# A change to a kernel

A Trainium2 kernel in raw Bass. Each change is traced through the code before it is run; then its result is given, and at the end why.

## The inputs

From the reference program:

~~~python
kernel_name = 'mk_xattn_ffn_d4_seqx_r4_7d67ff'
~~~

The reference program's inputs, by name, type and shape:

~~~text
x: float32 [8, 256, 256]
ctx_1024: float32 [8, 256, 256]
mask_BxS2_bk0: bool [8, 256]
L0_xattn_rms_scale: float32 [256]
L0_xattn_q_w: float32 [4, 256, 64]
L0_xattn_kv_w: float32 [2, 1, 256, 64]
L0_xattn_out_w: float32 [4, 64, 256]
L0_ffn_Wg: float32 [256, 8]
L0_ffn_W1: float32 [8, 256, 512]
L0_ffn_b1: float32 [8, 512]
L0_ffn_W2: float32 [8, 512, 256]
L0_ffn_b2: float32 [8, 256]
L1_xattn_Wq: float32 [256, 256]
L1_xattn_bq: float32 [256]
L1_xattn_Wk: float32 [256, 256]
L1_xattn_bk: float32 [256]
L1_xattn_Wv: float32 [256, 256]
L1_xattn_bv: float32 [256]
L1_xattn_Wo: float32 [256, 256]
L1_xattn_bo: float32 [256]
L1_ffn_gate_W: float32 [256, 8]
L1_ffn_gate_b: float32 [8]
L1_ffn_W1: float32 [8, 256, 512]
L1_ffn_b1: float32 [8, 512]
L1_ffn_W2: float32 [8, 512, 256]
L1_ffn_b2: float32 [8, 256]
L1_ffn_ln_gamma: float32 [256]
L1_ffn_ln_beta: float32 [256]
L2_xattn_ig_kernel: float32 [768, 4]
L2_xattn_ig_bias: float32 [4]
L2_xattn_fg_kernel: float32 [768, 4]
L2_xattn_fg_bias: float32 [4]
L2_xattn_outnorm_weight: float32 [4, 64]
L2_ffn_W_r: float32 [256, 256]
L2_ffn_W_k: float32 [256, 256]
L2_ffn_W_v: float32 [256, 256]
L2_ffn_mu_r: float32 [256]
L2_ffn_mu_k: float32 [256]
L3_xattn_Wq: float32 [256, 256]
L3_xattn_bq: float32 [256]
L3_xattn_Wk: float32 [256, 256]
L3_xattn_bk: float32 [256]
L3_xattn_Wv: float32 [256, 256]
L3_xattn_bv: float32 [256]
L3_xattn_Wo: float32 [256, 256]
L3_xattn_bo: float32 [256]
L3_ffn_router_w: float32 [8, 256]
L3_ffn_router_b: float32 [8]
L3_ffn_W: float32 [8, 256, 512]
L3_ffn_V: float32 [8, 256, 512]
L3_ffn_W_out: float32 [8, 512, 256]
~~~

## The kernel

This version passes the check below. Parts that the changes do not touch are left out, as marked.

~~~python
from contextlib import ExitStack
import numpy as np
import concourse.bass as bass
from concourse import mybir
F32 = mybir.dt.float32
BF16 = mybir.dt.bfloat16
I32 = mybir.dt.int32
U32 = mybir.dt.uint32
U8 = mybir.dt.uint8
ALU = mybir.AluOpType
ACT = mybir.ActivationFunctionType
AX = mybir.AxisListType
P = 128
B, S, D = 8, 256, 256
TPB = S // P
NT = B * TPB
DC = D // P
LN_EPS = 1e-5
E, H = 8, 512
HC = H // P
R = 128
TILES = 2 * B * S // R + E
CAPACITY = 512
# ... lines 24 to 34 left out
PRIMED = 1
MINUS_ONES = float(np.array([0xBF80BF80], np.uint32).view(np.float32)[0])
def prime(eng, *sems):
    for sem in sems:
        eng.sem_inc(sem, PRIMED)
# ... lines 40 to 45 left out
    def sem(n):
        made.append(nc.alloc_semaphore(name + n))
        return made[-1]
# ... lines 49 to 84 left out
class Chain:
    def __init__(self, eng, sem, base=0):
        self.eng, self.sem, self.base, self.n = eng, sem, base, 0
    def __call__(self, ins):
        self.n += 1
        ins.then_inc(self.sem, 1)
        self.eng.wait_ge(self.sem, self.base + self.n)
def bcast(ap, n):
    return ap.unsqueeze(2).to_broadcast([ap.shape[0], ap.shape[1], n])
def keep_busy(pe, G, bank, n):
    for _ in range(n):
        pe.matmul(bank[:, 0:S], G.const("ident"), G.consts[:, 0:S], start=True, stop=True)
# ... lines 97 to 103 stand in the diff
    BEHIND = 3
    LAST = PAIRS * B
    X, PS, name = G.X, G.PS, layer + "_"
    w, vec, w_landed = G.weights["w_" + layer], G.weights["v_" + layer], G.landed[layer]
    sb = lambda n, shape, dt=F32: ctx.enter_context(nc.sbuf_tensor(name + n, shape, dt))
    sem = lambda n: sems(name + n)
    nbq = sb("nbq", [P, 2 * DC])
    q_scale = sb("q_scale", [P, 2])
    ctxT = sb("ctxT", [P, 2, DC, S])
# ... lines 113 to 124 left out
    arrived_s, summed = sem("arrived"), sem("summed")
# ... lines 126 to 136 left out
    bo_added, added = sem("bo_added"), sem("added")
    bq, bk = vec[:, 0:2 * DC], vec[:, 2 * DC:4 * DC]
    bv, bo = vec[:, 4 * DC:4 * DC + D], vec[:, 4 * DC + D:4 * DC + 2 * D]
    ps_x, ps_q, ps_o, ps_m = PS[0], PS[1], PS[6], PS[7]
# ... lines 141 to 146 stand in the diff
            sync.dma_start(ctxT[:, b % 2, :, :], ctx_t[b].rearrange("(c p) n -> p c n", p=P)).then_inc(ctx_landed[b % 2], 16)
# ... lines 148 to 153 stand in the diff
            if b >= 4:
                rt.root(pool, b - 4)
                rt.normalize(pool, b - 4)
            if b < B:
                pair = slice(TPB * b, TPB * (b + 1))
# ... lines 159 to 172 left out
    def scalar_program(act):
# ... lines 174 to 176 left out
        act.mul(q_scale[:, 1:2], G.const("odd16"), -0.25).then_inc(nbq_ready, 1)
# ... lines 178 to 215 left out
        for u in range(LAST + PAIRS):
# ... lines 217 to 225 left out
                queries(b + 1)
            if s == 2 and b + 1 < B:
                keys(b + 1)
            if s == 4 and b >= 2:
# ... lines 230 to 236 stand in the diff
        def arrive(b, part):
            tiles, pair = (TPB * b, TPB * b + 1), slice(TPB * b, TPB * (b + 1))
            after(vector, arrived_s, arrived[0])
            if part < 2:
                if not incoming:
                    return
                if part == 0:
                    vector.wait_ge(incoming.landed[b % 2], 16 * (b // 2 + 1))
# ... lines 245 to 248 left out
                if part:
                    ins.then_inc(summed, 1)
                    vector.wait_ge(summed, b + 1)
# ... lines 252 to 280 left out
        def maximum(n):
# ... lines 282 to 286 left out
            vector.tensor_reduce(nmax[:, p, :, at], ps_s[n % 2][:, :].rearrange("p (k s) -> p k s", s=S),
                                 AX.X, ALU.min).then_inc(max_ready, 1)
# ... lines 289 to 303 left out
        def add(b):
# ... lines 305 to 307 left out
            vector.tensor_tensor(x, ps_q[:, :].rearrange("p (k d) -> p k d", d=D), x, ALU.add).then_inc(added, 1)
        rt.begin(vector)
        values(0)
        for u in range(LAST + PAIRS):
            b, s = divmod(u, PAIRS)
            if s == 0 and b >= 2:
                vector.wait_ge(added, b - 1)
# ... lines 315 to 335 left out
        vector.wait_ge(added, B)
    def tensor_program(pe):
# ... lines 338 to 351 left out
        def project_k(b):
            pe.wait_ge(ctx_landed[b % 2], 16 * (b // 2 + 1))
            after(pe, q_ready, b + 1 if b else 0)
            project(1, ctxT[:, b % 2, :, :]).then_inc(k_done, 1)
# ... lines 356 to 367 left out
        def project_v(b):
            to = ps_q if b else ps_o
# ... lines 370 to 497 left out
CAP_TILES = B * S // R + 1
REGION = CAP_TILES * R
SPARE = E * REGION
TOKENS = B * S
ROW = D + 8
TOK, TO, SHARE = D, D + 1, D + 2
LATER = 2 * ROW
class Dispatch:
    def __init__(self, nc, G, ctx, sems, name, layer, joint, capacity=None):
        sb = lambda n, shape, dt=F32: ctx.enter_context(nc.sbuf_tensor(name + n, shape, dt))
# ... lines 508 to 513 stand in the diff
        self.var_eps, self.rstd = sb("var_eps", [P, NT]), sb("rstd", [P, NT])
        self.xT = sb("xT", [P, 2, DC, S])
        self.logits, self.best = sb("logits", [P, 2, TPB, E]), sb("best", [P, NT, 8])
        self.best_at = sb("best_at", [P, NT, 8], U32)
        self.expert = sb("expert", [P, NT, 2])
        self.chosen = sb("chosen", [P, 2, TPB, 3, E], BF16)
        self.before, self.ones = sb("before", [P, P], BF16), sb("ones", [P, P], BF16)
        self.rank = sb("rank", [P, TPB, self.W, E])
        self.picked = sb("picked", [P, TPB, 2, E])
        self.src = sb("src", [P, NT, ROW])
        self.running = sb("running", [P, self.W, E])
        self.slot = sb("slot", [P, NT, 2])
        self.slots = sb("slots", [P, NT, 2], U32)
        self.tiles, self.tiles_i = sb("tiles", [P, self.W, E]), sb("tiles_i", [P, self.W, E], I32)
        self.first = sb("first", [P, self.W, E])
        self.bounds = sb("bounds", [P, self.W, 3, E], I32)
        self.chain_s, self.ran = sem("chain"), 0
        self.moments_ready, self.rstd_ready, self.xn_ready = sem("moments_ready"), sem("rstd_ready"), sem("xn_ready")
        self.xT_done, self.xT_ready, self.logits_done = sem("xT_done"), sem("xT_ready"), sem("logits_done")
        self.chosen_ready, self.counted, self.placed = sem("chosen_ready"), sem("counted"), sem("placed")
        self.weight, self.total = sb("weight", [P, 2, TPB, E]), sb("total", [P, TPB])
# ... lines 535 to 540 left out
    def chain(self, vector, ins):
        self.ran += 1
        ins.then_inc(self.chain_s, 1)
        vector.wait_ge(self.chain_s, self.ran)
    def begin(self, vector):
        for k in range(self.W):
            vector.tensor_copy(self.running[:, k, :], self.G.const("region"))
# ... lines 548 to 554 stand in the diff
            ins = vector.bn_stats(self.stats[:, t, :], self.G.X[:, t, :])
        self.chain(vector, ins)
        for t in (TPB * b, TPB * b + 1):
            ins = vector.bn_aggr(self.moments[:, t, :], self.stats[:, t, :])
        self.chain(vector, ins)
        pair = slice(TPB * b, TPB * (b + 1))
# ... lines 561 to 566 left out
    def normalize(self, eng, b):
        eng.wait_ge(self.rstd_ready, b + 1)
# ... lines 569 to 572 left out
    def turn(self, pe, b):
        to = self.turned_in[b % len(self.turned_in)]
# ... lines 575 to 581 left out
    def turned(self, act, b):
        act.wait_ge(self.xT_done, b + 1)
        after(act, self.logits_done, b - 1)
        act.copy(self.xT[:, b % 2, :, :].rearrange("p c s -> p (c s)"),
                 self.turned_in[b % len(self.turned_in)][:, :]).then_inc(self.xT_ready, 1)
# ... lines 587 to 589 left out
        at, n = {"rank": (0, TPB * self.W * E), "total": (64, self.W * E)}[part]
        return self.counts_in[:, at:at + n]
    def route(self, pe, b):
        to = self.small(b, "logits")
        pe.wait_ge(self.xT_ready, b + 1)
# ... lines 595 to 600 left out
    def choose(self, vector, b):
        pair, q = slice(TPB * b, TPB * (b + 1)), b % 2
        vector.wait_ge(self.logits_done, b + 1)
        after(vector, self.counted, b - 1)
        vector.tensor_tensor(self.logits[:, q, :, :], self.small(b, "logits").rearrange("p (t e) -> p t e", e=E),
                             self.bias[:, :].unsqueeze(1).to_broadcast([P, TPB, E]), ALU.add).then_inc(self.logits_read, 1)
        vector.wait_ge(self.logits_read, b + 1)
# ... lines 608 to 614 stand in the diff
        for k in range(TPB):
            ins = vector.max_index(self.best_at[:, TPB * b + k, :], self.best[:, TPB * b + k, :], self.logits[:, q, k, :])
        self.chain(vector, ins)
        self.chain(vector, vector.tensor_copy(self.expert[:, pair, :], self.best_at[:, pair, 0:2]))
        self.chain(vector, vector.tensor_tensor(self.chosen[:, q, :, 0:2, :],
                                                self.G.const("iota").unsqueeze(1).unsqueeze(1).to_broadcast([P, TPB, 2, E]),
# ... lines 621 to 627 left out
    def count(self, pe, b):
        which = slice(2, 3) if self.joint else slice(0, 2)
        of = lambda t: self.chosen[:, b % 2, t, which, :].rearrange("p k e -> p (k e)")
        n = self.W * E
        rank, total = self.small(b, "rank"), self.small(b, "total")
        before, ones = self.before[:, :], self.ones[:, :]
# ... lines 634 to 638 left out
        pe.matmul(total, ones, of(0), start=True, stop=False)
        pe.matmul(total, ones, of(1), start=False, stop=True).then_inc(self.counted, 1)
    def place(self, vector, b):
# ... lines 642 to 648 left out
        vector.tensor_tensor(flat(self.running[:, :, :]), flat(self.running[:, :, :]), self.small(b, "total"),
                             ALU.add).then_inc(self.counts_read, 1)
# ... lines 651 to 653 left out
        self.chain(vector, vector.tensor_tensor(self.picked[:, :, :, :], self.chosen[:, q, :, 0:2, :], rank, ALU.mult))
        self.chain(vector, vector.tensor_reduce(self.slot[:, pair, :], self.picked[:, :, :, :], AX.X, ALU.add))
        if self.joint:
            vector.tensor_copy(self.src[:, pair, TO:TO + 1], self.expert[:, pair, 0:1])
        else:
# ... lines 659 to 666 stand in the diff
    def scatter(self, pool, b):
        pool.wait_ge(self.placed, b + 1)
        for t in (TPB * b, TPB * b + 1):
            for k in range(2):
                rows = self.G.rows[0 if self.joint or k == 0 else 1]
                pool.indirect_dma_start(rows[:, :], bass.IndirectOffsetOnAxis(self.slots[:, t, k:k + 1], 0),
                                        self.src[:, t, :], None).then_inc(self.scattered, 16)
# ... lines 674 to 676 left out
    def rows(self, n):
        rows = self.G.rows[n]
        return rows.rearrange("(n k) d -> n (k d)", k=2) if n else rows
    def bound(self, vector):
        chain = lambda ins: self.chain(vector, ins)
        region = self.G.const("region").unsqueeze(1).to_broadcast([P, self.W, E])
        tiles, first = self.tiles[:, :, :], self.first[:, :, :]
# ... lines 684 to 697 left out
        chain(vector.scalar_tensor_tensor(out=tiles, in0=region, scalar=1.0 / R, in1=first, op0=ALU.mult, op1=ALU.subtract))
        vector.tensor_copy(self.bounds[:, :, 1, :], tiles).then_inc(self.bounds_ready, 1)
    def pad(self, eng, n, pads, experts):
        for e in experts:
            at = eng.value_load(self.bounds[0:1, n, 2, e:e + 1], min_val=0, max_val=SPARE - R)
            eng.dma_start(self.rows(n)[bass.ds(at, R), :], pads[e % 2][:, :]).then_inc(self.padded[n][e], 16)
class Pass:
    def __init__(self, sem, p):
        s = lambda n: sem(f"{n}{p}_")
        self.x_landed, self.xT_done, self.xT_ready = s("x_landed"), s("xT_done"), s("xT_ready")
        self.h_done, self.hT_ready = s("h_done"), [s("hT0_ready"), s("hT1_ready")]
        self.gate_ready, self.gated = s("gate_ready"), s("gated")
# ... lines 710 to 717 stand in the diff
    X, PS = G.X, G.PS
    sb = lambda m, shape, dt=F32: ctx.enter_context(nc.sbuf_tensor(name + m, shape, dt))
    sem = lambda n: sems(name + n)
    up = [[sb(f"up{q}{i}", [P, DC, H]) for i in range(UP)] for q in range(WB)]
    down = [sb(f"down{q}", [P, HC, D]) for q in range(WB)]
    b1, b2 = sb("b1", [P, E, HC]), sb("b2", [P, E, D])
    xt, xT = sb("xt", [P, LATER if BOOST else ROW]), sb("xT", [P, DC, R])
    hT, gate = sb("hT", [P, HC, R]), sb("gate", [P, HC, R]) if GLU else None
    y, z, y2 = sb("y", [P, 2, ROW]), sb("z", [P, 2, D]), sb("y2", [P, D])
# ... lines 727 to 739 stand in the diff
    width = [ROW, LATER]
    pads = [[sb(f"pad{p}{k}", [P, width[p]]) for k in range(2)] for p in range(len(passes))]
    zeroed = sem("zeroed")
    def ends_of(eng, p):
        return [eng.value_load(rt.bounds[0:1, p, 0, e:e + 1], min_val=0, max_val=TILES) for e in range(E)]
# ... lines 745 to 748 left out
    def rows_of(eng, p, e):
        start = eng.value_load(rt.bounds[0:1, p, 1, e:e + 1], min_val=0, max_val=E * CAP_TILES)
        return lambda j: rt.rows(p)[bass.ds(((j + start).with_bounds(min_val=0, max_val=E * CAP_TILES - 1)) * R, R), :]
    def all_stored(eng, at, count):
        pairs = (count + 1) >> 1
# ... lines 754 to 780 stand in the diff
        if biases is not None:
            sync.dma_start(b1[:, :, :].rearrange("p e c -> p (e c)"), biases[0]).then_inc(biases_landed, 16)
            sync.dma_start(b2[:, :, :].rearrange("p e d -> p (e d)"), biases[1]).then_inc(biases_landed, 16)
        if BOOST:
            sync.dma_start(beta[:, :], affine[:, D:2 * D]).then_inc(affine_landed, 16)
# ... lines 786 to 788 left out
        for p, at in enumerate(passes):
# ... lines 790 to 796 left out
            def tiles(e, lo, hi):
                sync.wait_ge(rt.padded[p][e], 16)
                rows = rows_of(sync, p, e) if e else first
                with sync.Fori(lo, hi) as j:
                    sync.wait_ge(at.xT_ready, PRIMED + j)
                    sync.dma_start(xt[:, 0:width[p]], rows(j)).then_inc(at.x_landed, 16)
            count = each_expert(ends, tiles)
            sync.wait_ge(at.xT_ready, PRIMED + count)
            sync.dma_start(xt[:, 0:width[p]], rt.rows(p)[0:R, :]).then_inc(at.x_landed, 16)
            all_stored(sync, at, count)
# ... lines 807 to 816 stand in the diff
        for p, at in enumerate(passes):
            for i, k in enumerate((0, 1, 1)):
                at_row = 2 * TOKENS + (3 + 3 * p + i) * R
                pool.dma_start(G.yout[at_row:at_row + R, :], X[:, 0, :]).then_inc(at.stored[k], 16)
# ... lines 821 to 824 left out
        rt.pad(pool, 0, pads[0], range(5, E))
        pool.wait_ge(rt.bounds_ready, 1)
        if BOOST:
            rt.pad(pool, 1, pads[1], range(E))
# ... lines 829 to 834 stand in the diff
                    x = X[:, TPB * b:TPB * (b + 1), :]
                    pool.tensor_tensor(x, x, beta[:, :].unsqueeze(1).to_broadcast([P, TPB, D]), ALU.add)
            with pool.Fori(0, (count + 1) >> 1) as j:
# ... lines 838 to 848 stand in the diff
            eng.dma_start(up[q][i][:, :, :], weights[i][e].rearrange("(c p) n -> p c n", p=P)).then_inc(weights_landed[q], 16)
# ... lines 850 to 860 stand in the diff
            act.wait_ge(biases_landed, 32)
        act.wait_ge(rt.bounds_ready, 1)
        for p, at in enumerate(passes):
            prime(act, at.gate_ready)
            if not GLU:
                prime(act, at.hT_ready[0])
            ends = ends_of(act, p)
            def expert(e, lo, hi):
                n = E * p + e
                if n + WB - 1 < E * len(passes):
                    if e:
                        act.wait_ge(at.y_done, PRIMED + lo)
                    elif p:
                        act.wait_ge(passes[0].y_done, PRIMED + count)
                    load(act, n + WB - 1)
                with act.Fori(lo, hi) as j:
                    act.wait_ge(at.h_done, PRIMED + 2 * j + 1)
                    if GLU:
                        act.wait_ge(at.gated, PRIMED + j)
                        act.activation(gate[:, :, :].rearrange("p c r -> p (c r)"), ps_h[1][:, :],
                                       ACT.Sigmoid).then_inc(at.gate_ready, 1)
                    else:
                        for m in HALVES[0]:
                            ins = act.activation(hT[:, m, :], ps_h[0][:, m * R:(m + 1) * R], ACT.Relu,
# ... lines 885 to 893 stand in the diff
            lo, _ = CONST["pads"]
            trash, none, beside = (G.consts[:, lo + k:lo + k + 1] for k in range(3))
            tiles = [pad for of in pads for pad in of]
            for pad in tiles:
                ins = vector.memset(pad[:, :], 0.0)
            ins.then_inc(zeroed, 1)
            vector.wait_ge(zeroed, 1)
            for p in range(len(passes)):
                for k in range(2):
                    vector.tensor_scalar(pads[p][k][:, TOK:TOK + 1], trash, float(R * k), None, ALU.add)
                    if BOOST and p == 0:
                        vector.tensor_scalar(pads[p][k][:, TO:TO + 1], beside, float(2 * R * k), None, ALU.add)
# ... lines 906 to 912 left out
        rt.place(vector, B - 1)
        rt.bound(vector)
        shares = Chain(vector, share_s)
# ... lines 916 to 943 stand in the diff
            def xT_of(j):
                vector.wait_ge(at.xT_done, PRIMED + j + 1)
                vector.wait_ge(at.h_done, PRIMED + 2 * j)
                vector.tensor_copy(xT[:, :, :].rearrange("p c r -> p (c r)"), ps_t[:, 0:D]).then_inc(at.xT_ready, 1)
            def marked(j):
                vector.wait_ge(at.x_landed, PRIMED + 16 * j + 16)
                vector.tensor_copy(marks[:, bass.ds(j, 1), :].rearrange("p o k -> p (o k)"), xt[:, TOK:TOK + 4]).then_inc(at.marked, 1)
                if p:
                    based(j)
            def based(j):
                if not isinstance(j, int):
                    vector.wait_ge(at.y_ready, PRIMED + j - 1)
                vector.scalar_tensor_tensor(out=base[:, bass.ds(j % 2, 1), :].rearrange("p o d -> p (o d)"),
                                            in0=xt[:, ROW:ROW + D], scalar=xt[:, SHARE:SHARE + 1], in1=xt[:, 0:D],
# ... lines 958 to 964 stand in the diff
                    if GLU:
                        flat = lambda a: a[:, :, :].rearrange("p c r -> p (c r)")
                        vector.wait_ge(at.gate_ready, PRIMED + j + 1)
                        vector.wait_ge(at.y_done, PRIMED + j)
                        vector.tensor_tensor(flat(hT), ps_h[1][:, :], flat(gate), ALU.mult).then_inc(at.gated, 1)
                        vector.wait_ge(at.gated, PRIMED + j + 1)
                        vector.wait_ge(at.h_done, PRIMED + 2 * j + 2)
                        for i, (m, _) in enumerate(HALVES):
                            part = flat(hT)[:, m * R:(m + 2) * R]
                            vector.tensor_tensor(part, ps_h[0][:, m * R:(m + 2) * R], part, ALU.mult).then_inc(at.hT_ready[i], 1)
                    else:
                        if p:
                            marked(j + 1)
                        vector.wait_ge(at.h_done, PRIMED + 2 * j + 2)
# ... lines 979 to 981 left out
                        ins.then_inc(at.hT_ready[1], 1)
                    if not p:
                        marked(j + 1)
                    xT_of(j + 1)
                    out_to = lambda a: a[:, bass.ds(j % 2, 1), 0:D].rearrange("p o d -> p (o d)")
                    mark = lambda k: marks[:, bass.ds(j, 1), k]
# ... lines 988 to 1001 stand in the diff
                        vector.wait_ge(at.based, PRIMED + j + 1)
                        vector.scalar_tensor_tensor(out=out_to(z), in0=y2[:, :], scalar=mark(3),
                                                    in1=base[:, bass.ds(j % 2, 1), :].rearrange("p o d -> p (o d)"),
                                                    op0=ALU.mult, op1=ALU.add).then_inc(at.y_ready, 1)
                    else:
# ... lines 1007 to 1015 stand in the diff
        keep_busy(pe, G, PS[7], 6)
        rt.turn(pe, B - 1)
        rt.route(pe, B - 1)
        keep_busy(pe, G, PS[7], 2)
        rt.count(pe, B - 1)
        keep_busy(pe, G, PS[7], 22)
        pe.wait_ge(rt.bounds_ready, 1)
        for p, at in enumerate(passes):
            prime(pe, at.xT_done, at.h_done, at.y_done)
            ends = ends_of(pe, p)
            def transposes(j):
                pe.wait_ge(at.x_landed, PRIMED + 16 * j + 16)
                pe.wait_ge(at.xT_ready, PRIMED + j)
                for c in range(DC):
                    to = ps_t[:, c * R:(c + 1) * R]
# ... lines 1031 to 1039 left out
            def expert(e, lo, hi):
# ... lines 1041 to 1043 left out
                with pe.Fori(lo, hi) as j:
                    pe.wait_ge(at.xT_ready, PRIMED + j + 1)
# ... lines 1046 to 1054 left out
                    pe.wait_ge(at.y_ready, PRIMED + j)
                    for i, half in enumerate(HALVES):
                        pe.wait_ge(at.hT_ready[i], PRIMED + j + 1)
# ... lines 1058 to 1062 left out
def shared(nc, ctx, name):
    sems = semaphores(nc, ctx, name)
    return sems, ctx.enter_context(nc.sbuf_tensor(name + "took", [P, NT, 2, D], F32))
class Handed:
    def __init__(self, nc, G, ctx, sems):
        self.yout = G.yout
        self.ring = ctx.enter_context(nc.sbuf_tensor("ring", [P, 2, TPB, 2, D], F32))
        self.share = ctx.enter_context(nc.sbuf_tensor("ring_share", [P, 2, NT], F32))
        self.landed = [sems(f"ring{r}_landed") for r in range(2)]
    def load(self, eng, b):
        rows = self.yout[2 * S * b:2 * S * (b + 1), :].rearrange("(i p k) d -> p i (k d)", i=TPB, k=2)
        eng.dma_start(self.ring[:, b % 2, :, :, :].rearrange("p i k d -> p i (k d)"), rows).then_inc(self.landed[b % 2], 16)
# ... lines 1075 to 1079 left out
def l0(nc, G, a, handed):
    with ExitStack() as ctx:
        sems, took = shared(nc, ctx, "l0_")
        rt = Dispatch(nc, G, ctx, sems, "r0_", "route0", True)
        attend = l0_attention(nc, G, ctx, sems, took, a, rt)
        experts = moe_block(nc, G, ctx, sems, took, "f0_", rt, (a["W1_0"], a["W2_0"]), (a["b1_0"], a["b2_0"]), leaving=handed)
        in_one_block(nc, G.PS, rt, attend, experts)
def l1(nc, G, a, handed):
    with ExitStack() as ctx:
        sems, took = shared(nc, ctx, "l1_")
        rt = Dispatch(nc, G, ctx, sems, "r1_", "route1", False)
        attend = mha_block(nc, G, ctx, sems, took, "mha1", a["ctxT"], rt, handed)
        experts = moe_block(nc, G, ctx, sems, took, "f1_", rt, (a["W1_1"], a["W2_1"]), (a["b1_1"], a["b2_1"]), affine=a["affine1"])
        in_one_block(nc, G.PS, rt, attend, experts)
def l3(nc, G, a):
# ... lines 1095 to 1103 stand in the diff
    HEADS, DH, HALF = 4, 64, 32
    RMS_EPS = 1e-6
    X, PS, name = G.X, G.PS, "a0_"
    sb = lambda n, shape, dt=F32: ctx.enter_context(nc.sbuf_tensor(name + n, shape, dt))
    sem = lambda n: sems(name + n)
    w, wk, wv, gain = (G.weights[n] for n in ("w_att0", "wk_att0", "wv_att0", "gain_att0"))
    context = sb("context", [P, NT, D])
    mask, fill = sb("mask", [P, B, S], U8), sb("fill", [P, B, S], BF16)
    kept = took[:, 8:12, :, :].rearrange("p a i s -> p (a i) s")
    share = sb("share", [P, P], BF16)
# ... lines 1114 to 1127 left out
    chain_s, squares_ready, factors_ready = sem("chain"), sem("squares_ready"), sem("factors_ready")
# ... lines 1129 to 1134 left out
    encT_ready, out_done, added = sem("encT_ready"), sem("out_done"), sem("added")
    ps_x, ps_k, ps_o, ps_p, ps_s = PS[0], PS[1], PS[2], PS[3], PS[4:8]
    def sync_program(sync):
        def load(b, c):
            pair = slice(TPB * b, TPB * (b + 1))
            sync.dma_start(X[:, pair, :], G.x_rows[:, pair, :]).then_inc(x_in[b], 16)
# ... lines 1141 to 1149 left out
        for layer in KEPT:
# ... lines 1151 to 1168 left out
    def scalar_program(act):
# ... lines 1170 to 1172 left out
        act.dma_start(mask[:, :, :].rearrange("p b s -> p (b s)"), a["kept"].to_broadcast([P, B * S])).then_inc(mask_in, 16)
# ... lines 1174 to 1214 left out
        act.copy(kept[:, :, :], mask[:, :, :]).then_inc(kept_ready, 1)
# ... lines 1216 to 1246 left out
    def vector_program(vector):
        step = Chain(vector, chain_s)
        vector.memset(share[:, :], 1.0 / HALF).then_inc(share_ready, 1)
# ... lines 1250 to 1275 left out
        def turn_k(b):
            vector.wait_ge(k_done, b + 1)
            after(vector, k_spread, b)
            vector.tensor_tensor(k_parts[:, :], ps_k[:, 0:S], G.const("turnk"), ALU.mult).then_inc(k_turned, 1)
# ... lines 1280 to 1290 left out
        def maximum(b, h):
            vector.wait_ge(s_done, HEADS * b + h + 1)
            vector.tensor_reduce(nmax[:, b % 2, h, :], ps_s[h][:, :].rearrange("p (i s) -> p i s", s=S),
                                 AX.X, ALU.min).then_inc(max_ready, 1)
# ... lines 1295 to 1299 left out
        def add(b):
            vector.wait_ge(out_done, b + 1)
            x = X[:, TPB * b:TPB * (b + 1), :]
            vector.tensor_tensor(x, ps_o[:, :].rearrange("p (i d) -> p i d", d=D), x, ALU.add).then_inc(added, 1)
# ... lines 1304 to 1350 left out
    def tensor_program(pe):
# ... lines 1352 to 1389 left out
        def scores(b):
# ... lines 1391 to 1393 left out
            for i in range(TPB):
                for part in (None, 0, 1):
                    for h in range(HEADS):
                        rows, to = slice(HALF * h, HALF * (h + 1)), ps_s[h][:, i * S:(i + 1) * S]
# ... lines 1398 to 1479 left out
def l2(nc, G, a):
    HEADS, DH = 4, 64
# ... lines 1482 to 1486 left out
    X, PS, name = G.X, G.PS, "l2_"
    with ExitStack() as ctx:
        sb = lambda n, shape, dt=F32: ctx.enter_context(nc.sbuf_tensor(name + n, shape, dt))
        sem = semaphores(nc, ctx, name)
        gates_w, gate_bias, out_gain = (G.weights[n] for n in ("gates_2", "gate_bias_2", "out_gain_2"))
        ctxT = sb("ctxT", [P, B, DC, S])
# ... lines 1493 to 1511 left out
        total, root = sb("total", [P, TPB, HEADS]), sb("root", [P, TPB, HEADS])
# ... lines 1513 to 1517 left out
        laid, gates_summed = sem("laid"), sem("gates_summed")
        chain_s, act_s = sem("chain"), sem("act_steps")
# ... lines 1520 to 1523 left out
        summed, g_ready, gT_done, m_ready = sem("summed"), sem("g_ready"), sem("gT_done"), sem("m_ready")
# ... lines 1525 to 1528 left out
        h_ready, gained, added = sem("h_ready"), sem("gained"), sem("added")
# ... lines 1530 to 1701 left out
        def _(vector):
            step = Chain(vector, chain_s)
# ... lines 1704 to 1889 left out
        def _(pe):
# ... lines 1891 to 1926 left out
            def sum_up(b):
# ... lines 1928 to 1931 left out
                pe.matmul(ps_g[:, at(1)], G.const("upto"), lf[:, 1, :], start=False, stop=True).then_inc(summed, 1)
# ... lines 1933 to 1958 left out
            def qk(b, c):
# ... lines 1960 to 1963 left out
                for k, to, lo in BLOCKS:
                    for j in range(2):
                        half = slice(DH * j, DH * (j + 1))
# ... lines 1967 to 2014 left out
            pe.wait_ge(laid, 1)
# ... lines 2016 to 2026 left out
            pe.wait_ge(laid, 2)
# ... lines 2028 to 2071 left out
class Shared:
    def __init__(self, X, consts, PS):
        self.X, self.consts, self.PS = X, consts, PS
    def const(self, name):
        lo, hi = CONST[name]
        return self.consts[:, lo:hi]
# ... lines 2078 to 2086 left out
def build(nc, a, out):
    x_rows = a["x"].rearrange("b (k p) d -> p (b k) d", p=P)
    out_rows = out.rearrange("b (k p) d -> p (b k) d", p=P)
    with ExitStack() as ctx:
        X = ctx.enter_context(nc.sbuf_tensor("X", [P, NT, D], F32))
        consts = ctx.enter_context(nc.sbuf_tensor("consts", [P, CONSTS], F32))
        PS = [ctx.enter_context(nc.psum_tensor(f"bank{i}", [P, 512], F32)) for i in range(8)]
        G = Shared(X, consts, PS)
        G.weights, G.landed = {}, {}
        for layer, parts in KEPT.items():
# ... lines 2097 to 2103 stand in the diff
        def keep(eng, layer):
            for n, shape in KEPT[layer]:
                to, source = G.weights[n], a[n]
                if len(shape) == 3:
                    to, source = to[:, :, :, :].rearrange("p i c n -> p (i c) n"), source.rearrange("i (c p) n -> p (i c) n", p=P)
                elif len(shape) == 2:
                    to, source = to[:, :, :], source.rearrange("(c p) n -> p c n", p=P)
                else:
                    to = to[:, :]
                eng.dma_start(to, source).then_inc(G.landed[layer], 16)
        G.keep = keep
        for layer in LAYERS:
            layer(nc, G, a)
        with nc.Block() as block:
            @block.sync
            def _(sync):
                for layer, parts in KEPT.items():
                    sync.wait_ge(G.landed[layer], 16 * len(parts))
# ... lines 2122 to 2148 left out
    for n, at, by in (("q", S, np.float32(-(HEAD ** -0.5))), ("k", 0, np.float32(1.0))):
# ... lines 2150 to 2156 left out
    for half in range(2):
# ... lines 2158 to 2160 left out
def kernel(**inputs):
# ... lines 2162 to 2165 left out
    rows = lambda a: np.broadcast_to(a.reshape(1, -1), (P, a.size))
    chunks = lambda a: T(a.reshape(-1, P))
    cat = lambda *a: np.ascontiguousarray(np.concatenate(a, axis=1))
    laid = {"x": i["x"], "consts": constants(), "ctx": i["ctx_1024"],
# ... lines 2170 to 2172 left out
    half = np.arange(P)[:, None] % 32
    own = [half < 16, half >= 16]
# ... lines 2175 to 2205 left out
        laid[name] = np.ascontiguousarray(value)
# ... lines 2207 to 2211 left out
~~~

## The check

Each version is built for the chip and then run in the instruction-level simulator with its race detector on. The run must end, and the outputs must be finite and agree with the reference within bounds. A version can fail by a data race, a semaphore race, a deadlock, NaN or inf, wrong values, a read of memory that it has not written, or a refusal by the build. The simulator fills memory that was never written with NaN and refuses most reads of bytes that still belong to an earlier tile.

## Change 1, to the kernel above

~~~diff
--- before.py
+++ after.py
@@ -97,7 +97,7 @@
 def after(eng, sem, count):
     if count > 0:
         eng.wait_ge(sem, count)
-def mha_block(nc, G, ctx, sems, took, layer, ctx_t, rt, incoming=None):
+def mha_block(nc, G, ctx, sems, took, layer, ctx_t, rt, incoming=None, laid=None):
     HEADS, DH = 16, D // 16
     VW, SLOTS = 32, 8
     PAIRS = HEADS // 2
@@ -141,6 +141,9 @@
     ps_s, ps_t = [PS[2], PS[3]], [PS[4], PS[5]]
     def place(i):
         return i // 8, i // 4 % 2, 32 * (i % 4)
+    def lay(eng, b):
+        eng.wait_ge(added, b + 1)
+        eng.dma_start(G.yout[S * b:S * (b + 1), :].rearrange("(i p) d -> p i d", p=P), X[:, TPB * b:TPB * (b + 1), :]).then_inc(laid, 16)
     def sync_program(sync):
         for b in range(B):
             after(sync, v_done, b - 1)
@@ -148,6 +151,11 @@
             if incoming and b >= 2:
                 sync.wait_ge(summed, b - 1)
                 incoming.load(sync, b)
+            if laid and b >= 3:
+                lay(sync, b - 3)
+        if laid:
+            for b in range(B - 3, B):
+                lay(sync, b)
     def gpsimd_program(pool):
         pool.wait_ge(w_landed, 16 * 2)
         for b in range(B + 3):
@@ -230,7 +238,7 @@
                 rt.turned(act, b - 2)
             if s == 6 and b:
                 enc_turned(b - 1)
-            if s == 7 and b >= 2 and not rt.joint:
+            if s == 7 and b >= 2 and rt.weighs:
                 rt.weigh(act, b - 2)
     def vector_program(vector):
         arrived = [0]
@@ -508,6 +516,8 @@
         sem = lambda n: sems(name + n)
         self.G, self.joint, self.capacity = G, joint, capacity
         self.W = 1 if joint else 2
+        self.weighs = capacity is not None or not joint
+        self.weighed_over = 2 if capacity else E
         self.w, self.bias = G.weights["w_" + layer], G.weights["b_" + layer]
         self.w_landed = G.landed[layer]
         self.stats, self.moments = sb("stats", [P, NT, 6]), sb("moments", [P, NT, 2])
@@ -548,7 +558,7 @@
         vector.tensor_copy(self.before[:, :], self.G.const("before"))
         vector.tensor_copy(self.ones[:, :], self.G.const("ones"))
         self.chain(vector, vector.memset(self.src[:, :, D:ROW], 0.0))
-        self.chain(vector, vector.tensor_scalar(self.src[:, :, TOK], self.G.const("token"), 1.0 if self.joint else 0.5, None,
+        self.chain(vector, vector.tensor_scalar(self.src[:, :, TOK], self.G.const("token"), 0.5 if self.weighs else 1.0, None,
                                                 ALU.mult))
     def moments_of(self, vector, b):
         for t in (TPB * b, TPB * b + 1):
@@ -608,7 +618,7 @@
         for k in range(TPB):
             ins = vector.max(self.best[:, TPB * b + k, :], self.logits[:, q, k, :])
         self.chain(vector, ins)
-        if not self.joint:
+        if self.weighs:
             best = self.best[:, pair, :]
             vector.tensor_tensor(self.weight[:, q, :, :], best, best[:, :, 0:1].to_broadcast([P, TPB, E]),
                                  ALU.subtract).then_inc(self.shifted, 1)
@@ -659,8 +669,9 @@
             second = self.slot[:, pair, 1:2]
             vector.tensor_scalar(self.src[:, pair, TO:TO + 1], second, 2.0, 1.0, ALU.mult, ALU.add)
             self.chain(vector, vector.tensor_scalar(second, second, 2.0, None, ALU.mult))
+        if self.weighs:
             vector.wait_ge(self.weighed, b + 1)
-            self.chain(vector, vector.tensor_reduce(self.total[:, :], self.weight[:, q, :, :], AX.X, ALU.add))
+            self.chain(vector, vector.tensor_reduce(self.total[:, :], self.weight[:, q, :, 0:self.weighed_over], AX.X, ALU.add))
             self.chain(vector, vector.reciprocal(self.total[:, :], self.total[:, :]))
             vector.tensor_tensor(self.src[:, pair, SHARE:SHARE + 2], self.weight[:, q, :, 0:2], bcast(self.total[:, :], 2), ALU.mult)
         vector.tensor_copy(self.slots[:, pair, :], self.slot[:, pair, :]).then_inc(self.placed, 1)
@@ -710,8 +721,8 @@
         self.y_done, self.y_ready, self.stored = s("y_done"), s("y_ready"), [s("stored0"), s("stored1")]
         self.based, self.summed = s("based"), s("summed")
         self.marked = s("marked")
-def moe_block(nc, G, ctx, sems, took, name, rt, weights, biases, capacity=None, over_all=True, affine=None, out_rows=None, leaving=None):
-    GLU, BOOST = biases is None, affine is not None
+def moe_block(nc, G, ctx, sems, took, name, rt, weights, biases, affine=None, laid=None, leaving=None):
+    GLU, BOOST, SUMMED = biases is None, affine is not None, laid is not None
     UP = len(weights) - 1
     WB = 3
     HALVES = ((0, 1), (2, 3))
@@ -727,13 +738,12 @@
     half, base = sb("half", [P, P]), sb("base", [P, 2, D])
     marks, to = sb("marks", [P, TILES + 1, 4]), sb("to", [P, 2], U32)
     weight, total = sb("weight", [P, NT, 8]), sb("total", [P, NT])
-    share, kept = leaving.share if leaving else sb("share", [P, 2, NT]), sb("kept", [P, NT, 2])
+    own, portion = sb("own", [P, 1]), sb("portion", [P, 1])
     beta = sb("beta", [P, D])
     biases_landed, affine_landed = sem("biases_landed"), sem("affine_landed")
     weights_landed = [sem(f"weights{q}_landed") for q in range(WB)]
     shifted, weight_ready, share_s = sem("shifted"), sem("weight_ready"), sem("shares")
-    took_landed = [sem(f"took{b}_landed") for b in range(B)]
-    added, out_stored = [sem("first_added"), sem("both_added")], sem("out_stored")
+    parted, portioned, emptied, out_stored = sem("parted"), sem("portioned"), sem("emptied"), sem("out_stored")
     went_on = sem("went_on")
     ps_t, ps_y, ps_h = PS[4], PS[5], [PS[6], PS[7]]
     passes = [Pass(sem, p) for p in range(2 if BOOST else 1)]
@@ -754,27 +764,10 @@
         for k in range(2):
             eng.wait_ge(at.stored[k], 16 * (k + 1) + 16 * pairs)
             eng.sem_inc(went_on, 1)
-    def combine(vector):
-        for step in range(NT + 1):
-            for behind, k in ((0, 0), (1, 1)):
-                t = step - behind
-                if not 0 <= t < NT:
-                    continue
-                if k == 0:
-                    vector.wait_ge(took_landed[t // TPB], 16)
-                else:
-                    vector.wait_ge(added[0], t + 1)
-                vector.scalar_tensor_tensor(out=X[:, t, :], in0=took[:, t, k, :], scalar=share[:, k, t:t + 1],
-                                            in1=X[:, t, :], op0=ALU.mult, op1=ALU.add).then_inc(added[k], 1)
-    def take(eng, parity):
-        for b in range(parity, B, 2):
-            eng.dma_start(took[:, TPB * b:TPB * (b + 1), :, :].rearrange("p i k d -> p i (k d)"),
-                          G.yout[2 * S * b:2 * S * (b + 1), :].rearrange("(i p k) d -> p i (k d)", i=TPB, k=2)).then_inc(took_landed[b], 16)
-    def give(eng, parity):
-        for b in range(parity, B, 2):
-            for tiles in (slice(TPB * b, TPB * (b + 1)),) if b < B - 1 else (slice(t, t + 1) for t in range(TPB * b, NT)):
-                eng.wait_ge(added[1], tiles.stop)
-                eng.dma_start(out_rows[:, tiles, :], X[:, tiles, :]).then_inc(out_stored, 16)
+    def give(eng, half):
+        rows = slice(half * P // 2, (half + 1) * P // 2)
+        summed = G.yout[0:TOKENS, :].rearrange("(p k) d -> p (k d)", p=P)
+        eng.dma_start(G.out_flat[rows, :], summed[rows, :]).then_inc(out_stored, 16)
     def sync_program(sync):
         for n in range(WB - 1):
             load(sync, n)
@@ -807,10 +800,9 @@
         if leaving:
             for b in range(2):
                 leaving.load(sync, b)
-        if out_rows is not None:
-            take(sync, 0)
+        if SUMMED:
             give(sync, 0)
-            sync.wait_ge(out_stored, 16 * (B + TPB - 1))
+            sync.wait_ge(out_stored, 16 * 2)
         sync.wait_ge(passes[-1].x_landed, PRIMED + 16 * count + 16)
         sync.sem_inc(went_on, 1)
     def gpsimd_program(pool):
@@ -829,6 +821,8 @@
         for p, at in enumerate(passes):
             away, width = (G.rows[1], ROW) if BOOST and p == 0 else (G.yout, D)
             count = pool.value_load(rt.bounds[0:1, p, 0, E - 1:E], min_val=1, max_val=TILES)
+            if SUMMED:
+                pool.wait_ge(laid, 16 * B)
             if p:
                 pool.wait_ge(affine_landed, 16)
                 for b in range(B):
@@ -838,11 +832,18 @@
                 for k in range(2):
                     pool.wait_ge(at.y_ready, PRIMED + 2 * j + k + 1)
                     pool.sem_inc(went_on, 1)
-                    if k:
+                    if SUMMED and not k:
+                        pool.wait_ge(at.stored[1], 32 + 16 * j)
+                        pool.sem_inc(went_on, 1)
+                    elif SUMMED:
+                        pool.wait_ge(at.stored[0], 32 + 16 * j)
+                        pool.sem_inc(went_on, 1)
+                    elif k:
                         pool.wait_ge(at.stored[1], 32 + 16 * j)
                         pool.sem_inc(went_on, 1)
                     pool.indirect_dma_start(away[:, :], bass.IndirectOffsetOnAxis(to[:, k:k + 1], 0),
-                                            (z if p else y)[:, k, 0:width], None).then_inc(at.stored[k], 16)
+                                            (z if p else y)[:, k, 0:width], None,
+                                            compute_op=ALU.add if SUMMED else ALU.bypass).then_inc(at.stored[k], 16)
     def load(eng, n):
         q, e = n % WB, n % E
         for i in reversed(range(UP)):
@@ -850,11 +851,11 @@
         eng.dma_start(down[q][:, :, :], weights[UP][e].rearrange("(c p) n -> p c n", p=P)).then_inc(weights_landed[q], 16)
     def scalar_program(act):
         rt.turned(act, B - 1)
-        if BOOST:
+        if BOOST or SUMMED:
             rt.weigh(act, B - 1)
         act.wait_ge(rt.ends_ready, 1)
         rt.pad(act, 0, pads[0], range(1, 5))
-        if not BOOST:
+        if leaving:
             act.wait_ge(shifted, 1)
             act.activation(weight[:, :, :], weight[:, :, :], ACT.Exp).then_inc(weight_ready, 1)
         if not GLU:
@@ -885,9 +886,8 @@
                                                  bias=b1[:, e, m:m + 1])
                         ins.then_inc(at.hT_ready[0], 1)
             count = each_expert(ends, expert)
-        if out_rows is not None:
+        if SUMMED:
             all_stored(act, passes[-1], count)
-            take(act, 1)
             give(act, 1)
     def vector_program(vector):
         def lay_pads():
@@ -916,28 +916,20 @@
         if BOOST:
             shares(vector.memset(y[:, :, D:ROW], 0.0))
             shares(vector.tensor_scalar(half[:, :], G.const("ident"), 0.5, None, ALU.mult))
-        if not BOOST:
+        if leaving:
             vector.tensor_tensor(weight[:, :, :], rt.best[:, :, :], rt.best[:, :, 0:1].to_broadcast([P, NT, 8]),
                                  ALU.subtract).then_inc(shifted, 1)
-        if capacity:
-            shares(vector.scalar_tensor_tensor(out=kept[:, :, :], in0=rt.expert[:, :, :], scalar=-float(REGION),
-                                               in1=rt.slot[:, :, :], op0=ALU.mult, op1=ALU.add))
-            shares(vector.tensor_scalar(kept[:, :, :], kept[:, :, :], float(capacity), None, ALU.is_lt))
         def share_out():
             vector.wait_ge(weight_ready, 1)
-            shares(vector.tensor_reduce(total[:, :], weight[:, :, :] if over_all else weight[:, :, 0:2], AX.X, ALU.add))
+            shares(vector.tensor_reduce(total[:, :], weight[:, :, :], AX.X, ALU.add))
             shares(vector.reciprocal(total[:, :], total[:, :]))
             for k in range(2):
-                ins = vector.tensor_tensor(share[:, k, :], weight[:, :, k], total[:, :], ALU.mult)
+                ins = vector.tensor_tensor(leaving.share[:, k, :], weight[:, :, k], total[:, :], ALU.mult)
             shares(ins)
-            if capacity:
-                for k in range(2):
-                    ins = vector.tensor_tensor(share[:, k, :], share[:, k, :], kept[:, :, k], ALU.mult)
-                shares(ins)
         if not GLU:
             vector.wait_ge(biases_landed, 32)
         for p, at in enumerate(passes):
-            prime(vector, at.xT_ready, at.hT_ready[1], at.y_ready, at.gated, at.marked, at.based, at.summed)
+            prime(vector, at.xT_ready, at.hT_ready[1], at.y_ready, at.gated, at.marked, at.based, at.summed, parted, portioned)
             if GLU:
                 prime(vector, at.hT_ready[0])
             ends = ends_of(vector, p)
@@ -958,7 +950,7 @@
                                             op0=ALU.mult, op1=ALU.add).then_inc(at.based, 1)
             marked(0)
             xT_of(0)
-            if not BOOST:
+            if leaving:
                 share_out()
             def expert(e, lo, hi):
                 with vector.Fori(lo, hi) as j:
@@ -988,14 +980,24 @@
                     vector.wait_ge(at.marked, PRIMED + j + 1)
                     vector.wait_ge(at.stored[0], 16 + 16 * (j >> 1))
                     vector.wait_ge(at.stored[1], 16 + 16 * ((j + 1) >> 1))
-                    if not BOOST:
+                    if SUMMED:
+                        vector.tensor_copy(to[:, bass.ds(j % 2, 1)], mark(0))
+                        vector.scalar_tensor_tensor(out=own[:, :], in0=mark(1), scalar=float(e), in1=mark(2),
+                                                    op0=ALU.is_equal, op1=ALU.mult).then_inc(parted, 1)
+                        vector.wait_ge(at.y_ready, PRIMED + j)
+                        vector.scalar_tensor_tensor(out=portion[:, :], in0=mark(1), scalar=float(e), in1=mark(3),
+                                                    op0=ALU.not_equal, op1=ALU.mult).then_inc(parted, 1)
+                        vector.wait_ge(parted, PRIMED + 2 * j + 2)
+                        vector.tensor_tensor(portion[:, :], portion[:, :], own[:, :], ALU.add).then_inc(portioned, 1)
+                    elif not BOOST:
                         vector.scalar_tensor_tensor(out=to[:, bass.ds(j % 2, 1)], in0=mark(1), scalar=float(e), in1=mark(0),
                                                     op0=ALU.not_equal, op1=ALU.add)
                     else:
                         vector.tensor_copy(to[:, bass.ds(j % 2, 1)], mark(0 if p else 1))
                     vector.wait_ge(at.y_done, PRIMED + j + 1)
                     if GLU:
-                        vector.tensor_copy(out_to(y), ps_y[:, 0:D]).then_inc(at.y_ready, 1)
+                        vector.wait_ge(portioned, PRIMED + j + 1)
+                        vector.tensor_scalar(out_to(y), ps_y[:, 0:D], portion[:, 0:1], None, ALU.mult).then_inc(at.y_ready, 1)
                     elif p:
                         vector.tensor_tensor(y2[:, :], ps_y[:, 0:D], b2[:, e, :], ALU.add).then_inc(at.summed, 1)
                         vector.wait_ge(at.summed, PRIMED + j + 1)
@@ -1007,9 +1009,13 @@
                         vector.tensor_tensor(out_to(y), ps_y[:, 0:D], b2[:, e, :], ALU.add).then_inc(at.y_ready, 1)
             count = each_expert(ends, expert)
             vector.wait_ge(at.y_ready, PRIMED + count)
-            vector.sem_inc(at.y_ready, 1)
-        if not leaving and not BOOST:
-            combine(vector)
+            if SUMMED:
+                vector.wait_ge(at.stored[0], 16 + 16 * (count >> 1))
+                vector.wait_ge(at.stored[1], 16 + 16 * ((count + 1) >> 1))
+                vector.tensor_scalar(y[:, bass.ds(count % 2, 1), 0:D].rearrange("p o d -> p (o d)"), y2[:, :], 0.0, None,
+                                     ALU.mult).then_inc(at.y_ready, 1)
+            else:
+                vector.sem_inc(at.y_ready, 1)
     def tensor_program(pe):
         pe.wait_ge(rt.w_landed, 32)
         rt.count(pe, B - 2)
@@ -1095,9 +1101,9 @@
     with ExitStack() as ctx:
         sems, took = shared(nc, ctx, "l3_")
         rt = Dispatch(nc, G, ctx, sems, "r3_", "route3", True, CAPACITY)
-        attend = mha_block(nc, G, ctx, sems, took, "mha3", a["ctxT"], rt)
-        experts = moe_block(nc, G, ctx, sems, took, "f3_", rt, (a["W_3"], a["V_3"], a["Wout_3"]), None, capacity=CAPACITY,
-                            over_all=False, out_rows=G.out_rows)
+        laid = sems("x_laid")
+        attend = mha_block(nc, G, ctx, sems, took, "mha3", a["ctxT"], rt, laid=laid)
+        experts = moe_block(nc, G, ctx, sems, took, "f3_", rt, (a["W_3"], a["V_3"], a["Wout_3"]), None, laid=laid)
         in_one_block(nc, G.PS, rt, attend, experts)
 MASK_FILL = 1e30
 def l0_attention(nc, G, ctx, sems, took, a, rt):
@@ -2097,7 +2103,7 @@
             G.landed[layer] = ctx.enter_context(nc.semaphore(f"weights_{layer}_landed"))
             for n, shape in parts:
                 G.weights[n] = ctx.enter_context(nc.sbuf_tensor("kept_" + n, [P] + shape, F32))
-        G.out_rows = out_rows
+        G.out_flat = out.rearrange("b s d -> (b s) d").rearrange("(p k) d -> p (k d)", p=P)
         G.rows = [nc.dram_tensor(f"rows{i}", ((i + 1) * (SPARE + 2 * R), ROW), F32, kind="Internal").ap() for i in range(2)]
         G.yout = nc.dram_tensor("yout", (2 * TOKENS + 9 * R, D), F32, kind="Internal").ap()
         G.x_rows, G.ctx_rows = x_rows, a["ctx"].rearrange("b (k p) d -> p (b k) d", p=P)
~~~

### Trace

1. The hunks in order:
- `mha_block` gains `laid`; `lay` copies X pairs into `yout[S*b:S*(b+1)]` on sync after `added`.
- scalar: `rt.weigh(act, b-2)` is now gated by `rt.weighs`.
- `Dispatch`: new `weighs` and `weighed_over`; TOK factor, softmax shift and share columns are gated by `weighs`.
- `moe_block`: `share`, `kept`, `took_landed`, `added` and `combine` go; `own`, `portion`, `parted`, `portioned` and `emptied` come.
- `give`: one DRAM-to-DRAM copy of half the rows per queue.
- pool: waits on `laid`, cross-waits on `stored`, and the scatter becomes ADD.
- vector: `to` becomes the bare token, y is scaled by `portion`, and a tail write to `y` reads `y2`.
- `l3` and `build`: wiring, `out_flat`.

2. Does the gating leave layers 0 and 1 alone? Layer 0 is joint with no capacity, so `weighs` is False, its TOK factor is 1.0, and `leaving` selects its shares. Layer 1 is not joint, so `weighs` is True, with factor 0.5 and all E columns. Both match the old branches. Layer 3 has capacity 512: `weighs` is True, factor 0.5, `weighed_over` 2. The old row was TOK + (0 or 1) in a 2*TOKENS array, so the token constant steps by 2 and 0.5 makes it the token index.

3. Does `lay` block sync? At b=3 the ctx load for batch 3 is already issued, then `eng.wait_ge(added, 1)`. Batch 0 needs only earlier loads. The last three lays come after the loop. In total 8 DMAs of 16 give 128, and pool waits `16 * B` = 128, the full total, which no subset of engine completions can reach. The rows are S*b + 128*i + p, the same as X tiles. Closed by `pool.wait_ge(laid, 16 * B)`.

4. Weights in layer 3: `choose` writes `weight` and increments `shifted`; act runs `weigh(b-2)` in the loop and `weigh(B-1)` under `if BOOST or SUMMED`. The visible calls in the loop cover 0 to B-3 when b runs to B-1; calls for B-2 would lie in the extra trips or left-out lines, and layer 1 uses the identical schedule. `place` waits `weighed, b + 1`, then sums columns 0 and 1, and chains the sum and the reciprocal. SHARE and SHARE+1 land in `src`; `slots` follows on the same strict FIFO queue and raises `placed`.

5. Share selection: marks holds TOK, TO, SHARE, SHARE+1. For expert e, `own` = (TO==e)*SHARE and `portion` = (TO!=e)*SHARE2; their sum is the right share. Semaphores: `parted` is primed to 1, and the j=0 wait is 3 after two increments; at j=5 it is 13. `portioned` waits 2 at j=0 and 7 at j=5. Overwriting `own` at j follows the vector's own wait `portioned, PRIMED + j` of trip j-1. Overwriting `portion` follows `vector.wait_ge(at.y_ready, PRIMED + j)`, which covers its reader. Both orderings hold.

6. Operands of the y write: `ps_y` is the only tensor from PSUM, `portion[:, 0:1]` is an SBUF pointer scalar, and the output is SBUF fp32. The Trainium skill limits a Vector instruction to one PSUM tensor input and does not count pointer scalars, so this is legal.

7. Do two accumulating scatters overlap? The skill's DMA page says an accumulate must wait for an earlier access to the same bytes. Primes leave `stored[0]`=16 and `stored[1]`=32. For j=0, k=0 the wait is `stored[1]` ≥ 32, met. For k=1 the wait is `stored[0]` ≥ 32, which is DMA 0 done. At j=1, k=0 the wait is 48, which is DMA 1 done. Every scatter follows the previous one. Repeated indices inside one scatter are also forbidden; a tile serves one expert, a token names an expert once, and a pad row takes a distinct trash row if the constant is per partition. No collision is visible.

8. Capacity: the `kept` factor goes away. Rows over 512 must now be excluded by the tile bounds, since they would add non-zero values. `self.capacity` is stored, and the lines of `bound` that could use it are left out, so nothing is concluded.

9. Trash rows: pads add `0 * y` to `yout` rows from the trash constant. An accumulate reads its destination. The priming copies cover only `2 * TOKENS + (3 + 3 * p + i) * R` and up, so rows below that were written only by pad rows of earlier layers. A pad row p is used only when the expert's remainder leaves that much room, and this differs by layer. Layer 3 may therefore read a trash row never written. This is possible, depends on counts, and remains in rows that `give` does not copy (`yout[0:TOKENS]`).

10. Exit of the vector loop: `tensor_scalar(y[:, count % 2], y2[:, :], 0.0, None, ALU.mult)`. Slot timing first. For count=33 the target is slot 1; the wait `stored[1]` ≥ 16+16*17 = 288 = 32+16*16 means the 16 earlier k=1 scatters are done. For count=32 slot 0 needs `stored[0]` ≥ 16+256, all 16 of its scatters. No hang, and no race on y.

11. Who writes `y2`? It is allocated as `sb("y2", [P, D])`. The only printed writer is `vector.tensor_tensor(y2[:, :], ps_y..., b2...)` under `elif p`. In layer 3 `affine` is None, so there is one pass with p=0, and `if GLU` takes the earlier branch anyway. The first biases load and `b2` are also off. Could a prologue write it? The printed memset is of `y[:, :, D:ROW]` under `if BOOST`. A few vector lines (906 to 912) and pool lines (821 to 824) are left out; before the change nothing printed in a GLU layer reads `y2`, so a write there has no printed purpose.

12. Does multiplying by 0.0 excuse the read? No: the operand is still fetched, and a NaN times 0.0 is NaN. If the bytes were used by a freed tensor of layers 0 to 2, they hold another tensor's data under another name. The read occurs on every run, for odd and even count alike. With odd count the tail is scattered into token rows of tile count-2 and a NaN would reach the output; with even count it stays in y.

13. Output: both queues call `all_stored` for pairs = (count+1)>>1 before `give`. Halves 0:64 and 64:128 of `(p k) d` rows tile the 2048 rows and match `out_flat`. Sync waits `16 * 2`, the full sum. This closes.

14. Ranking: the `y2` read in step 11 has no visible write and happens on every schedule. The trash-row read in step 9 is possible and comes earlier in time. The unseen capacity clip is not counted. Leftover finite bytes multiplied by zero would be harmless in value, which is the main way this could still pass. The forecast is a read of unwritten or foreign memory.

Verdict before the run: it reads memory that it has not written, or goes out of bounds (chance of passing: 36 in 100).

### Result

The version read memory that it had not written, or went out of bounds.

~~~text
RuntimeError: Attempt to read data for sbuf tensor f3_y2 (id: 270) accessed memory that's potentially conflicting with
  - f1_beta (line 730, 
~~~

## Trying a fix

Step 11 found it: `f3_y2` is the `y2` that the new tail `tensor_scalar` reads and layer 3 never writes. `f1_beta` is layer 1's tensor, whose bytes it overlaps; the message is cut there. A semaphore-ordered memset supplies the missing zeros.

~~~diff
--- before.py
+++ after.py
@@ -917,4 +917,7 @@
             shares(vector.memset(y[:, :, D:ROW], 0.0))
             shares(vector.tensor_scalar(half[:, :], G.const("ident"), 0.5, None, ALU.mult))
+        if SUMMED:
+            vector.memset(y2[:, :], 0.0).then_inc(emptied, 1)
+            vector.wait_ge(emptied, 1)
         if leaving:
             vector.tensor_tensor(weight[:, :, :], rt.best[:, :, :], rt.best[:, :, 0:1].to_broadcast([P, NT, 8]),
~~~

The whole of `y2` is zero and its write is waited for before any expert runs, so the tail reads finite bytes and adds zeros. `emptied` has no other printed use, and no tensor is added, so counts and space hold. The risk left: a trash row of `yout` read by an accumulate before any write, and the capacity limit in left-out lines. Both depend on unseen code, but neither looks probable. Chance of passing: 80 in 100.

The patched version passed the check.

The run confirms that a defined `y2` removes the refused read; the patched version was not run on a chip. This cures the fault and gives up no part of the change, at the price of one memset and one wait before the passes begin. The forecast's "adds zeros" holds where `count` is odd: with an even `count` the pool loop never scatters the tail's slot. Zeroing the `y` slot in the tail is another place.

## Why change 1 failed

What decides is the check's own rule: most reads of bytes that the version has not written, or that still belong to an earlier tile, fail the version, and here multiplying by 0.0 does not excuse the read. Before the change the tail was a bare `vector.sem_inc(at.y_ready, 1)`, so layer 3 had no printed read of `y2`.

On a chip, the stale bytes named are finite `beta` values if `beta` is, and times 0.0 they give zero; stale NaN or inf bits would give NaN, which an odd `count` scatters into token rows. The failing version was not run on one.

The trace in hindsight. The forecast was right, and steps 10 and 11 reached the reported read. Step 9 is right about the rows that the priming copies cover, and false, as worded, where it concludes "so rows below that were written only by pad rows of earlier layers": the loads in `Handed.load` show that `yout[0:2 * TOKENS]` holds layer 0's token results. Its remaining doubt, trash rows between 2 * TOKENS and 2 * TOKENS + 3 * R, rests on the pads constant, whose values are not printed; the patched version scatters to the same rows and passed.

Step 4's call for batch B-2 falls in the trips of `for u in range(LAST + PAIRS)` with b = B, if the left-out split of `u` is the one printed in the vector program. Step 8's capacity clip rests on left-out lines. Step 11 names one printed memset and passes over `vector.memset(pad[:, :], 0.0)` in `lay_pads`, which does not cover `y2` either. The result settles its doubt about an unseen write to `y2`: none covered it.

To carry over. When a buffer is reused as a source in a configuration of a shared builder, check that in that configuration some write to that buffer covers the bytes read and has ended before the read; in a Vector instruction, multiplying by 0.0 does not make an unwritten read legal.
